# A change to a kernel

A Trainium2 kernel in raw Bass. Each change is traced through the code before it is run; then its result is given, and at the end why.

## The inputs

From the reference program:

~~~python
kernel_name = 'mk_adaln_d1_jaxref_r8_a5ae19'
~~~

The reference program's inputs, by name, type and shape:

~~~text
L0_attn_x: float32 [2, 1024, 128]
L0_attn_in_proj_f: float32 [512, 128]
L0_attn_conv_w_f: float32 [256, 4]
L0_attn_conv_b_f: float32 [256]
L0_attn_x_proj_f: float32 [96, 256]
L0_attn_dt_w_f: float32 [256, 64]
L0_attn_dt_b_f: float32 [256]
L0_attn_A_log_f: float32 [256, 16]
L0_attn_D_f: float32 [256]
L0_attn_out_proj_f: float32 [128, 256]
L0_attn_in_proj_b: float32 [512, 128]
L0_attn_conv_w_b: float32 [256, 4]
L0_attn_conv_b_b: float32 [256]
L0_attn_x_proj_b: float32 [96, 256]
L0_attn_dt_w_b: float32 [256, 64]
L0_attn_dt_b_b: float32 [256]
L0_attn_A_log_b: float32 [256, 16]
L0_attn_D_b: float32 [256]
L0_attn_out_proj_b: float32 [128, 256]
L0_attn_ln_w: float32 [128]
L0_attn_ln_b: float32 [128]
L0_ffn_Wg: float32 [8, 128]
L0_ffn_W1: float32 [8, 128, 512]
L0_ffn_b1: float32 [8, 512]
L0_ffn_W2: float32 [8, 512, 128]
L0_ffn_b2: float32 [8, 128]
L0_c: float32 [2, 128]
L0_wmod: float32 [128, 768]
~~~

## The kernel

This version passes the check below. Parts that the changes do not touch are left out, as marked.

~~~python
import numpy as np
import concourse.bass as bass
from concourse import mybir
from contextlib import ExitStack
NB, L, D = 2, 1024, 128
DI, DS, DC, DR = 256, 16, 4, 64
E, TOPK, F = 8, 64, 512
P = 128
NH = DI // P
NBLK = L // P
CH = 512
NCH = L // CH
BPC = CH // P
XD = DR + 2 * DS
NU = 2 * NB
# ... lines 16 to 19 left out
NPAIR = E // 2
EPS = 1e-5
NBIAS = 2 * NH
WPARTS = [("a_log", 2 * NH * DS), ("dskip", 2 * NH),
          ("in_x", 2 * DI), ("in_z", 2 * DI), ("xproj", 2 * NH * XD), ("outproj", 2 * NH * D),
# ... lines 25 to 31 left out
               + [("DT", j) for j in range(4)] + [("DV", 0), ("DV", 1), ("DU", 2), ("DU", 3)])
LAST_ITEMS = [("YT", j) for j in range(4)] + [("O", j) for j in range(2)]
NORM_ITEMS = [("LT", 0), ("LT", 1), ("LG", 0), ("ST", 0), ("QT", 0), ("QE", 0), ("CT", 0), ("PS", 0)]
NORM_AT = {9: 0, 10: 1, 24: 5, 25: 6}
SCALE_AT, GAIN_AT, ADD_AT, LNX_AT = 12, 14, 16, 31
POW_AT = (10, 25)
NORM_ITEM_AT = {("LT", 0): 1, ("LT", 1): 2, ("LG", 0): 4, ("ST", 0): 8, ("QT", 0): 16, ("QE", 0): 17, ("CT", 0): 25,
                ("PS", 0): 27}
# ... lines 40 to 45 stand in the diff
NPICK = 2 * NR - 1
def parts_of(kind):
    return 4 if kind == "X" else 1 if kind in ("QT", "QE", "CT") else 2
def schedule():
    parts, softplus_at = [[] for _ in range(NT)], [0] * (NU - 1)
    for u in range(NU):
        items = []
        if u + 1 < NU:
# ... lines 54 to 93 left out
ORDER += [(k, j, NU - 1) for k, j in LAST_ITEMS] + [(k, j, 1) for k, j in NORM_ITEMS]
# ... lines 95 to 111 left out
def build_block(nc, x_d, mod_d, wpack_d, bcast_d, dtw_d, w1_d, w2_d, crow_d, out_d):
# ... lines 113 to 116 left out
    ctx = ExitStack()
    with ctx:
        def sb(name, shape):
            return ctx.enter_context(nc.sbuf_tensor(name, shape, fp32))
        def pb(name, shape):
            return ctx.enter_context(nc.psum_tensor(name, shape, fp32))
        def sem(name):
            return ctx.enter_context(nc.semaphore(name))
        x = sb("x", [P, NB, NBLK, D])
        acc = sb("acc", [P, NB, NBLK, D])
        hT = sb("hT", [P, NB, L + 2 * PAD])
        wp = sb("wp", [P, WCOLS])
        bias3 = ctx.enter_context(nc.sbuf_tensor("bias3", [3, 2, NH, P], mybir.dt.bfloat16))
        ones3 = ctx.enter_context(nc.sbuf_tensor("ones3", [3, 1], mybir.dt.bfloat16))
        part16 = ctx.enter_context(nc.sbuf_tensor("part16", [P, 2, NBIAS], mybir.dt.bfloat16))
        part32 = sb("part32", [P, NBIAS, 3])
        lnv = sb("lnv", [P, 2, D])
        dtw = sb("dtw", [DR, 2, DI])
        area1 = sb("area1", [P, 2, 2, NH, L])
        xc = [area1[:, p, 0] for p in range(2)]
        delta = [area1[:, p, 1] for p in range(2)]
# ... lines 138 to 146 left out
        hc = sb("hc", [P, 3, L])
# ... lines 148 to 156 left out
        ident = sb("ident", [P, P])
# ... lines 158 to 160 left out
        g0 = sb("g0", [P, NB, D])
        g1 = sb("g1", [P, NB, D])
        b2g = sb("b2g", [P, NB, E])
        st = sb("st", [P, NB * NBLK, 6])
        mv = sb("mv", [P, NB * NBLK, 2])
        rstd = sb("rstd", [P, NB * NBLK])
        nmr = sb("nmr", [P, NBLK])
        mhalf = sb("mhalf", [P, NB * NBLK])
# ... lines 169 to 174 stand in the diff
        def bank(it):
            n = NUMBER[it]
            if n >= NLAST:
                return [pro, dBu[1]][(n - NLAST) % 2]
            if n < NFIRST:
                return [pro, yT[:, 0, 0:BPC], yT[:, 0, BPC:NBLK], yT[:, 1, 0:BPC], yT[:, 1, BPC:NBLK]][n % 5]
            return pro
        def flat(b):
# ... lines 183 to 220 left out
        item_dve = sem("item_dve")
# ... lines 222 to 245 left out
        lnx_ready = sem("lnx_ready")
# ... lines 247 to 252 left out
        onehot_ready = sem("onehot_ready")
        gathered = sem("gathered")
        ext_ready = sem("ext_ready")
        slogits_ready = sem("slogits_ready")
        slots_shifted = sem("slots_shifted")
        slots_exp = sem("slots_exp")
        eot_ready = sem("eot_ready")
        eo_turned = sem("eo_turned")
# ... lines 261 to 266 stand in the diff
        down_ready = sem("down_ready")
        eo_ready = sem("eo_ready")
        scattered = sem("scattered")
        x2_ready = sem("x2_ready")
        s_w1 = sem("w1_loaded")
        s_w2 = sem("w2_loaded")
        s_out = sem("out_stored")
        def w(name, n=None):
            return wp[:, WAT[name]:WAT[name] + (dict(WPARTS)[name] if n is None else n)]
        def down_bank(q):
            return dBu[0] if q % 2 == 0 else dBu[2]
        def up_bank(q):
            return flat(yT[:, 0, q % 2 * BPC:(q % 2 + 1) * BPC])
# ... lines 280 to 284 left out
        def wait_item(eng, *it):
            if it[0] in BY_ACT:
                eng.wait_ge(item_act, count_of(it, BY_ACT))
            else:
                eng.wait_ge(item_dve, count_of(it, BY_DVE))
# ... lines 290 to 296 left out
        def xh(half):
            return yT[:, half].rearrange("p n t -> p (n t)")
# ... lines 299 to 302 left out
        convrow = hc[:, 0:2, :].rearrange("p a b -> p (a b)")
        convw = convrow.rearrange("p (d k c) -> p d k c", d=2, k=DC)
        gtemp = acc[:, 1, 0:3 * NB, :].rearrange("p n d -> p (n d)").rearrange("p (i s) -> p i s", i=3)
        convc = w("convc").rearrange("p (d h k) -> p d h k", d=2, h=NH)
        th0 = [hs[:, 0, :], hs[:, 2, :]]
        scB = area3[:, 5, 0:NB * P].rearrange("p (b d) -> p b d", b=NB)
        lnw, lnb = lnv[:, 0, :], lnv[:, 1, :]
        modp = area3[:, 4, 0:NB + 6 * D]
# ... lines 311 to 318 stand in the diff
        w2a = wtap[:, :, :, :].rearrange("p a b c -> p (a b c)").rearrange("p (e c h) -> p e c h", e=4, c=FC)
        w2b = hT[:, 0, 0:2 * F].rearrange("p (e c h) -> p e c h", e=2, c=FC)
        w2c = acc[:, 0, :, :].rearrange("p n d -> p (n d)").rearrange("p (e c h) -> p e c h", e=2, c=FC)
        w2s = [w2a[:, e] for e in range(4)] + [w2b[:, e] for e in range(2)] + [w2c[:, e] for e in range(2)]
        lnT = hT[:, :, 0:L]
        exT = hc[:, 2, :].rearrange("p (b s) -> p b s", b=NB)
        hid = hc[:, 1, :].rearrange("p (q i c k) -> p q i c k", q=2, i=2, c=FC)
        smT = xdbl[0:NQ * E, 0:QL]
        smW = xdbl[0:NQ * E, QL:2 * QL]
        best4 = xdbl[0:NQ * E, 2 * QL:2 * QL + TOPK]
        best4T = xdbl[0:TOPK, 2 * QL + TOPK:2 * QL + TOPK + NQ * E]
        fold = xdbl[0:E, 3 * QL:3 * QL + 2 * TOPK]
        foldW = xdbl[0:E, 3 * QL + 2 * TOPK:4 * QL]
        best = xdbl[0:E, 2 * QL:2 * QL + TOPK]
        spread = xdbl[0:E, 0:2 * P].rearrange("p (i s) -> p i s", i=2)
        same = xdbl[0:E, QL:QL + TOPK]
        room = xdbl[0:E, QL + TOPK:QL + TOPK + 1]
        eo = area3[:, 3, :].rearrange("p (b q h) -> p b q h", b=NB, q=NPAIR)
        lnx = pre[:, :, :].rearrange("p b (n d) -> p b n d", n=NBLK)
# ... lines 338 to 344 left out
        posT = th[:, 2 * P:3 * P].rearrange("p (b n e) -> p b n e", n=NBLK, b=NB)
        iotak = sb("iotak", [P, TOPK])
# ... lines 347 to 350 left out
        taken = th[:, 3 * P + NB * NPAIR * E:4 * P].rearrange("p (n e) -> p n e", e=E)
        block = ctx.enter_context(nc.Block())
        @block.sync
        def _(sp):
# ... lines 355 to 362 left out
            sp.dma_start(lnv[:, :, :].rearrange("p a b -> p (a b)"),
                         bcast_d[CONVW_COLS:CONVW_COLS + 2 * D].partition_broadcast(P)).then_inc(s_v, 16)
            for g in range(NG):
# ... lines 366 to 378 left out
                if g + 1 in DIRECT:
                    k = DIRECT.index(g + 1)
# ... lines 381 to 393 left out
        def _(g_):
            g_.memset(ident[:, :], 0.0).then_inc(s_c, 1)
# ... lines 396 to 400 left out
            g_.iota(iotak[:, :], [[1, TOPK]], base=1, channel_multiplier=0,
                    allow_small_or_imprecise_dtypes=True).then_inc(s_c, 1)
            g_.wait_ge(s_c, 7)
            g_.affine_select(out=ident[:, :], in_=ident[:, :], compare_op=ALU.not_equal, fill=1.0, base=0,
# ... lines 405 to 423 left out
            def direct_product(e):
                k, half = DIRECT.index(e // NH), e % NH
# ... lines 426 to 430 left out
            def rstd_pow(b):
                pows[0] += 1
                g_.wait_ge(var_ready, pows[0])
                rs = slice(b * NBLK, (b + 1) * NBLK)
                if b == 0:
                    g_.tensor_scalar(nmr[:, :], mv[:, rs, 0], -1.0, None, ALU.mult).then_inc(eps_added, 1)
                    g_.tensor_scalar(rstd[:, rs], mv[:, rs, 1], EPS, None, ALU.add).then_inc(eps_added, 1)
                    g_.wait_ge(eps_added, 2 * pows[0])
                    g_.tensor_tensor(rstd[:, rs], rstd[:, rs], mhalf[:, rs], ALU.pow).then_inc(pow_done, 1)
                    g_.wait_ge(pow_done, pows[0])
# ... lines 441 to 446 stand in the diff
            def first_add():
                g_.wait_ge(gained, 1)
                g_.tensor_tensor(x[:, 0], x[:, 0], acc[:, 0], ALU.add).then_inc(first_added, 1)
            for e in range(NT):
                g = e // NH
                if product_at(e) is not None:
                    pool_du(product_at(e), e // (DS * NH) + 1)
# ... lines 454 to 460 left out
                if e >= 3:
                    g_.wait_ge(yacc_done, e - 2)
                g_.tensor_tensor(hc[:, e % 3, :], hs[:, e % 3, :], Cb[:, g % 3, :], ALU.mult).then_inc(hc_done, 1)
                t2 = e - NH * DS * (NU - 2)
                if t2 in POW_AT:
                    rstd_pow(0)
                elif t2 == GAIN_AT:
# ... lines 468 to 478 stand in the diff
        def _(act):
            cnt = [0]
            def then_wait(ins):
                cnt[0] += 1
                ins.then_inc(act_step, 1)
                act.wait_ge(act_step, cnt[0])
            act.wait_ge(s_m, 16)
# ... lines 486 to 491 left out
            def modulate(b):
                act.wait_ge(xn_turned, b + 1)
                for c in range(NCH):
                    src = yT[:, 0, c * BPC:(c + 1) * BPC].rearrange("p n t -> p (n t)") if b == 0 else dBu[1 + c][:, :]
# ... lines 496 to 541 left out
            def exp_chunk(e, i):
# ... lines 543 to 546 left out
                nc.scalar.activation(dBu[q % 3][:, :], delta[par][:, half, c * CH:(c + 1) * CH], ACT.Exp,
                                     scale=Aneg[:, dr, half, s:s + 1]).then_inc(da_ready, 1)
            def scale_block(g, n):
                u, s = divmod(g, DS)
                _, _, par = unit(u)
                return nc.scalar.activation(dBuT[:, SCALED.index(g) % 2, n, :], duT[par][:, n, :], ACT.Copy,
                                            scale=bT[:, par, n, s:s + 1])
            def scale_blocks(g, i):
# ... lines 555 to 561 left out
                if SCALED.index(g) >= 2:
                    old = SCALED[SCALED.index(g) - 2]
                    freed = list(chunks(old // DS)).index(c)
# ... lines 565 to 574 left out
            def logits_exp(b):
                wait_item(act, "LG", 0, b)
                rs = slice(b * NBLK, (b + 1) * NBLK)
                nc.scalar.activation(lg[:, rs, :], lg[:, rs, :], ACT.Exp).then_inc(exp_ready, 1)
# ... lines 579 to 598 left out
            for e in range(NT):
# ... lines 600 to 627 left out
                elif e == NH * DS * (NU - 2) + LNX_AT:
                    first_norm(2, lnx, x).then_inc(lnx_ready, 1)
                if e == NH * DS * (NU - 1) + SOFTMAX_AT - 1:
                    logits_exp(0)
            for k, j in LAST_ITEMS:
                item_a(k, j, NU - 1)
            def gathered_tokens(b):
                act.wait_ge(gathered, b + 1)
                nc.scalar.activation(exT[:, b, :], dBu[0][:, :], ACT.Identity,
                                     bias=modT[:, 3, b:b + 1], scale=modT[:, 4, b:b + 1]).then_inc(ext_ready, 1)
            def slots_softmax(b):
                act.wait_ge(slots_shifted, b + 1)
                nc.scalar.activation(slg[:, b], slg[:, b], ACT.Exp).then_inc(slots_exp, 1)
            def keep_turned(b, m):
                q, c = divmod(m, NCH)
                act.wait_ge(turned, b * 2 * NPAIR + m + 1)
                nc.scalar.activation(onehotT[:, b, q, c * BPC:(c + 1) * BPC, :], yT[:, 1, c * BPC:(c + 1) * BPC],
                                     ACT.Copy).then_inc(kept_act, 1)
            def keep_down(b, q):
                act.wait_ge(down_ready, b * NPAIR + q + 1)
                for e in (2 * q, 2 * q + 1):
                    last = nc.scalar.activation(eoT[:, e, :], down_bank(q)[:, e % 2 * TOPK:(e % 2 + 1) * TOPK], ACT.Identity,
                                                bias=b2g[:, b, e:e + 1], scale=modT[:, 5, b:b + 1])
                last.then_inc(eot_ready, 1)
            def hidden(b, q):
                act.wait_ge(up_ready, b * NPAIR + q + 1)
                if q >= 2:
                    act.wait_ge(down_ready, b * NPAIR + q - 1)
                for i in range(2):
                    for c in range(FC):
                        at = (i * FC + c) * TOPK
                        last = nc.scalar.activation(hid[:, q % 2, i, c, :], up_bank(q)[:, at:at + TOPK],
                                                    ACT.Gelu_apprx_tanh, bias=b1c[:, 2 * q + i, c:c + 1])
                last.then_inc(gelu_ready, 1)
            def keep_eo(b, q):
                act.wait_ge(gcol_ready, 1)
                act.wait_ge(eo_turned, b * NPAIR + q + 1)
                nc.scalar.activation(eo[:, b, q, :], down_bank(q)[:, P:2 * P], ACT.Copy,
                                     scale=gcol[:, b, q:q + 1]).then_inc(eo_ready, 1)
# ... lines 667 to 687 stand in the diff
            keep_eo(0, 1)
            keep_down(0, 2)
            keep_down(0, 3)
            keep_eo(0, 2)
            keep_eo(0, 3)
            gathered_tokens(1)
            slots_softmax(1)
            for q in range(NPAIR):
                hidden(1, q)
                keep_turned(1, 2 * q)
        @block.vector
        def _(dve):
            cnt = [0]
            def step(ins):
                cnt[0] += 1
                ins.then_inc(dve_step, 1)
                dve.wait_ge(dve_step, cnt[0])
# ... lines 705 to 715 left out
            def x_norm(b):
                dve.wait_ge(xrstd_ready, b + 1)
                for n in range(NBLK):
                    r = b * NBLK + n
                    last = nc.vector.tensor_scalar(acc[:, b, n, :], x[:, b, n, :], mv[:, r, 0:1], rstd[:, r:r + 1],
                                                   ALU.subtract, ALU.mult)
# ... lines 722 to 727 left out
            for b in range(NB):
                last = nc.vector.tensor_copy(scB[:, b, :], scT[:, 2, b:b + 1].to_broadcast([P, P]))
# ... lines 730 to 758 left out
            def bias_parts():
                dve.wait_ge(scaled_ready, 1)
                step(nc.vector.tensor_copy(part32[:, :, 0], part16[:, 0, :]))
                step(nc.vector.tensor_tensor(part32[:, :, 2], biasc, part32[:, :, 0], ALU.subtract))
                step(nc.vector.tensor_copy(part16[:, 1, :], part32[:, :, 2]))
                step(nc.vector.tensor_copy(part32[:, :, 1], part16[:, 1, :]))
                nc.vector.tensor_tensor(part32[:, :, 2], part32[:, :, 2], part32[:, :, 1],
                                        ALU.subtract).then_inc(parts_ready, 1)
            def keep_gate_rows():
                dve.wait_ge(gab_ready, 1)
                nc.vector.tensor_copy(gtemp[:, 0, :], dBu[0][:, 0:NB * D]).then_inc(gab_kept, 1)
# ... lines 770 to 783 left out
            def other_weights():
# ... lines 785 to 788 left out
                for dr in range(2):
                    for half in range(NH):
                        at = WAT["dskip"] + dr * NH + half
                        last = nc.vector.tensor_scalar(dskip[:, dr, half, :], ident[:, :], wp[:, at:at + 1], None, ALU.mult)
# ... lines 793 to 801 left out
            def gates():
                dve.wait_ge(s_v, 32)
                for b in range(NB):
                    ga = gtemp[:, 0, b * D:(b + 1) * D]
# ... lines 806 to 810 left out
            def add_ln_b(b):
                step(nc.vector.tensor_tensor(x[:, b], x[:, b], g0[:, b:b + 1, :].to_broadcast([P, NBLK, D]), ALU.add))
            def item_v(kind, j, u):
# ... lines 814 to 817 left out
                if kind == "X":
                    dve.wait_ge(tanh_ready, count_of(it, ("X", "Z")))
                    nc.vector.scalar_tensor_tensor(xc[par][:, half, c * CH:(c + 1) * CH], th[:, :], 1.0, src,
                                                   ALU.add, ALU.mult).then_inc(item_dve, 1)
                elif kind == "Z":
                    dve.wait_ge(tanh_ready, count_of(it, ("X", "Z")))
                    nc.vector.scalar_tensor_tensor(gz[par][:, 2 * j:2 * j + 2, :].rearrange("p n d -> p (n d)"),
                                                   Bb[:, 0:CH] if u == NU - 1 else th[:, :], 1.0, src,
                                                   ALU.add, ALU.mult).then_inc(item_dve, 1)
                elif kind == "DV":
                    dve.wait_ge(pro_ready, NUMBER[it] + 1)
                    nc.vector.tensor_copy(duT[par][:, c * BPC:(c + 1) * BPC, half * P:(half + 1) * P],
                                          src.rearrange("p (n d) -> p n d", n=BPC)).then_inc(item_dve, 1)
                elif kind == "BT":
                    dve.wait_ge(pro_ready, NUMBER[it] + 1)
                    nc.vector.tensor_copy(bT[:, par, :, :],
                                          src[:, 0:NBLK * 2 * DS].rearrange("p (n s) -> p n s", n=NBLK)[:, :, 0:DS]
                                          ).then_inc(item_dve, 1)
                elif kind == "LG":
# ... lines 837 to 840 left out
                    nc.vector.tensor_tensor(lg[:, rs, :], logits, lmax[:, rs].unsqueeze(2).to_broadcast([P, NBLK, E]),
                                            ALU.subtract).then_inc(item_dve, 1)
                elif kind == "ST":
                    dve.wait_ge(pro_ready, NUMBER[it] + 1)
                    nc.vector.tensor_copy(smT, src[0:NQ * E, 0:QL]).then_inc(item_dve, 1)
                    wait_item(dve, *it)
                elif kind == "QT":
                    dve.wait_ge(pro_ready, NUMBER[it] + 1)
                    nc.vector.tensor_copy(best4T, src[0:TOPK, 0:NQ * E]).then_inc(item_dve, 1)
                elif kind == "QE":
                    lists = src[0:E, 0:NQ * TOPK].rearrange("p (q k) -> p q k", q=NQ)
# ... lines 852 to 854 left out
                    nc.vector.tensor_tensor(fold.rearrange("p (q k) -> p q k", q=2), lists[:, 0:2, :], others,
                                            ALU.max).then_inc(item_dve, 1)
                    wait_item(dve, *it)
                elif kind == "CT":
                    cuts = src[:, 0:E].unsqueeze(1).to_broadcast([P, NBLK, E])
                    dve.wait_ge(pro_ready, NUMBER[it] + 1)
                    nc.vector.tensor_tensor(marks[:, :, 0, :], sm[:, u], cuts, ALU.is_gt)
                    nc.vector.tensor_tensor(marks[:, :, 1, :], sm[:, u], cuts, ALU.is_equal).then_inc(item_dve, 1)
                elif kind == "PS":
                    counts = src[:, 0:NBLK * 2 * E].rearrange("p (n i e) -> p n i e", n=NBLK, i=2)
                    pos = posT[:, u]
                    dve.wait_ge(pro_ready, NUMBER[it] + 1)
                    step(nc.vector.tensor_copy(rooms[:, :], src[:, NBLK * 2 * E:NBLK * 2 * E + E]))
                    step(nc.vector.tensor_tensor(pos, counts[:, :, 1, :],
                                                 rooms[:, :].unsqueeze(1).to_broadcast([P, NBLK, E]), ALU.min))
                    step(nc.vector.tensor_tensor(taken, counts[:, :, 1, :], pos, ALU.is_equal))
# ... lines 871 to 877 stand in the diff
                    if dr == 0:
                        nc.vector.tensor_copy(dst, src).then_inc(item_dve, 1)
                    else:
                        nc.vector.tensor_tensor(dst, src, dst, ALU.add).then_inc(item_dve, 1)
            def norm_stage(b, stage):
                rows = range(b * NBLK, (b + 1) * NBLK)
                rs = slice(b * NBLK, (b + 1) * NBLK)
# ... lines 885 to 901 left out
                else:
                    dve.wait_ge(rstd_ready, 2 * b + 2)
                    for r in rows:
                        last = nc.vector.tensor_scalar(lnx[:, b, r % NBLK, :], x[:, b, r % NBLK, :], mv[:, r, 0:1],
                                                       rstd[:, r:r + 1], ALU.subtract, ALU.mult)
                    last.then_inc(lnx_ready, 1)
            def scan_chunk(e, i):
# ... lines 909 to 913 left out
                if direct:
                    if i == 0:
                        dve.wait_ge(direct_ready, NH * DIRECT.index(e // NH) + e % NH + 1)
# ... lines 917 to 924 left out
                decay, inflow = dA[:, e % 3, lo:hi], dBu[q % 3][:, :]
# ... lines 926 to 933 left out
            def gate(u, half):
# ... lines 935 to 938 left out
                nc.vector.tensor_tensor(at, yT[:, half], at, ALU.mult).then_inc(gate_done, 1)
            def softmax(b):
# ... lines 941 to 944 left out
                nc.vector.tensor_tensor(sm[:, b], lg[:, rs, :], lsum[:, rs].unsqueeze(2).to_broadcast([P, NBLK, E]),
# ... lines 946 to 962 left out
                else:
                    step(nc.vector.max(row, src))
            def cut_rows(b):
                last = best[:, TOPK - 1:TOPK]
                nc.vector.tensor_copy(spread[:, 0, :], last.to_broadcast([E, P])).then_inc(cut_ready, 1)
                step(nc.vector.tensor_scalar(same, best, last, None, ALU.is_equal))
                step(nc.vector.tensor_reduce(room, same, AX.X, ALU.add))
# ... lines 970 to 980 stand in the diff
                step(nc.vector.tensor_reduce(smax[:, b], slogits, AX.X, ALU.max))
                nc.vector.tensor_tensor(slg[:, b], slogits, smax[:, b].unsqueeze(2).to_broadcast([P, NPAIR, E]),
                                        ALU.subtract).then_inc(slots_shifted, 1)
            def slots_weights(b):
                dve.wait_ge(slots_exp, b + 1)
                step(nc.vector.tensor_reduce(smax[:, b], slg[:, b], AX.X, ALU.add))
                step(nc.vector.reciprocal(smax[:, b], smax[:, b]))
                step(nc.vector.tensor_tensor(gtmp[:, b], slg[:, b], emask[:, :, :], ALU.mult))
                step(nc.vector.tensor_reduce(gcol[:, b], gtmp[:, b], AX.X, ALU.add))
                ins = nc.vector.tensor_tensor(gcol[:, b], gcol[:, b], smax[:, b], ALU.mult)
                if b == 0:
                    ins.then_inc(gcol_ready, 1)
                else:
                    step(ins)
            def add_experts(b):
                for c in range(NCH):
                    dve.wait_ge(scattered, NCH * b + c + 1)
                    ns = slice(c * BPC, (c + 1) * BPC)
                    nc.vector.tensor_tensor(x[:, b, ns, :], yT[:, 0, ns, :], x[:, b, ns, :], ALU.add).then_inc(x2_ready, 1)
# ... lines 1000 to 1050 left out
            def shifted_norm(b):
                rows = range(b * NBLK, (b + 1) * NBLK)
                for r in rows:
                    last = nc.vector.scalar_tensor_tensor(acc[:, b, r % NBLK, :], acc[:, b, r % NBLK, :], mv[:, r, 0:1],
                                                          g1[:, b, :], ALU.subtract, ALU.mult)
# ... lines 1056 to 1066 left out
            build_onehot(0, range(NBLK))
            for k, j in LAST_ITEMS:
                item_v(k, j, NU - 1)
            norm_stage(1, 0)
            norm_stage(1, 1)
            shifted_norm(1)
            add_norm(1)
            norm_stage(1, 5)
# ... lines 1075 to 1086 stand in the diff
                pick_experts(1, k)
            cut_rows(1)
            item_v("CT", 0, 1)
            item_v("PS", 0, 1)
            build_onehot(1, range(NBLK))
            add_experts(0)
            slots_shift(1)
            slots_weights(1)
            def keep_down(b, q):
                dve.wait_ge(down_ready, b * NPAIR + q + 1)
                for e in (2 * q, 2 * q + 1):
                    last = nc.vector.tensor_scalar(eoT[:, e, :], down_bank(q)[:, e % 2 * TOPK:(e % 2 + 1) * TOPK], modT[:, 5, b:b + 1],
                                                   b2g[:, b, e:e + 1], ALU.mult, ALU.add)
                last.then_inc(eot_ready, 1)
# ... lines 1101 to 1104 left out
            for q in range(NPAIR):
                dve.wait_ge(turned, 2 * NPAIR + 2 * q + 2)
                nc.vector.tensor_copy(onehotT[:, 1, q, BPC:NBLK, :], yT[:, 1, BPC:NBLK]).then_inc(kept_dve, 1)
                if q:
                    keep_down(1, q - 1)
                if q >= 2:
                    keep_eo(1, q - 2)
            keep_down(1, NPAIR - 1)
# ... lines 1113 to 1116 left out
        def _(pe):
            def mm(out, lhsT, rhs, start, stop):
                return nc.tensor.matmul(out, lhsT, rhs, start=start, stop=stop, skip_group_check=True)
            def turn(out, in_, start, idn=None):
                return nc.tensor.matmul(out, in_, ident[:, :] if idn is None else idn, start=start, stop=True,
                                        is_transpose=True, skip_group_check=True)
            pe.wait_ge(s_c, 10)
            pe.wait_ge(siluc_ready, 1)
            for j in range(6):
                last = mm(pro[:, NB * j:NB * (j + 1)], wmod[:, j * D:(j + 1) * D], scT[:, 2, :], True, True)
            last.then_inc(mod_ready, 1)
            def turn_xn(b):
                pe.wait_ge(xn_ready, b + 1)
                for n in range(NBLK):
                    dst = yT[:, 0, n, :] if b == 0 else dBu[1 + n // BPC][:, n % BPC * P:(n % BPC + 1) * P]
                    last = turn(dst, acc[:, b, n, :], True)
# ... lines 1133 to 1136 left out
            for half in range(NH):
                for c in range(NCH):
                    last = mm(xh(half)[:, c * CH:(c + 1) * CH], inx[:, 0, half * P:(half + 1) * P],
                              hT[:, 0, PAD + c * CH:PAD + (c + 1) * CH], True, True)
                last.then_inc(xh_ready, 1)
            for b in range(NB):
                last = mm(dBu[0][:, b * D:(b + 1) * D], scB[:, b, :], wmod[:, 2 * D:3 * D], True, True)
            last.then_inc(gab_ready, 1)
            def turn_parts():
                pe.wait_ge(parts_ready, 1)
                pe.wait_ge(modt_ready, 1)
                for k in range(NBIAS):
                    last = turn(pro[0:3, k * P:(k + 1) * P], part32[:, k, :], True)
                last.then_inc(parts_turned, 1)
            def item_t(it, part):
# ... lines 1152 to 1161 left out
                if kind == "X":
                    at = c * CH + (part if dr == 0 else 2 * PAD - part)
                    last = mm(dst, wtap[:, dr, part, half * P:(half + 1) * P], hT[:, b, at:at + CH], part == 0, False)
                    if part == DC - 1:
                        last = mm(dst, bias3[:, dr, half, :], ones3[:, 0:1].to_broadcast([3, CH]), False, True)
                elif kind == "Z":
                    at = PAD + (2 * j + part) * P
                    last = mm(dst[:, part * DI:(part + 1) * DI], hT[:, b, at:at + P], wz[:, dr, :], True, True)
                elif kind == "B":
# ... lines 1171 to 1175 left out
                    last = mm(dst[0:XD, :], xproj[:, dr, part, :], xc[par][:, part, j * CH:(j + 1) * CH],
                              part == 0, part == NH - 1)
                elif kind == "BT":
                    if part == 0:
                        wait_item(pe, "B", 1, u)
                    for n in range(part * BPC, (part + 1) * BPC):
                        last = turn(dst[:, n * 2 * DS:(n + 1) * 2 * DS], xdbl[DR:XD, n * P:(n + 1) * P], True,
                                    ident[DR:XD, DR:XD])
                elif kind == "DT":
                    at = c * CH + part * CH // 2
                    last = mm(dst[:, part * CH // 2:(part + 1) * CH // 2], dtw[:, dr, half * P:(half + 1) * P],
                              xdbl[0:DR, at:at + CH // 2], True, True)
                elif kind in ("DU", "DV"):
                    if part == 0:
                        pe.wait_ge(du_ready, NH * u + half + 1)
                    for i in (2 * part, 2 * part + 1):
                        at = c * CH + i * P
                        last = turn(dst[:, i * P:(i + 1) * P], du[:, half, at:at + P], True)
                elif kind == "YT":
                    if part == 0:
                        pe.wait_ge(gate_done, NH * (u + 1))
                    for i in (2 * part, 2 * part + 1):
                        last = turn(dst[:, i * P:(i + 1) * P], gz[par][:, c * BPC + i, half * P:(half + 1) * P], True)
                elif kind == "LT":
                    if part == 0:
                        pe.wait_ge(lnx_ready, u + 1)
                    for i in (2 * part, 2 * part + 1):
                        last = turn(dst[:, i * P:(i + 1) * P], lnx[:, u, j * BPC + i, :], True)
                elif kind == "LG":
                    if part == 0:
                        wait_item(pe, "LT", 1, u)
                    for n in range(part * BPC, (part + 1) * BPC):
                        last = mm(dst[:, n * E:(n + 1) * E], lnT[:, u, n * P:(n + 1) * P], w("wg"), True, True)
                elif kind == "ST":
                    if part == 0:
                        pe.wait_ge(sm_ready, u + 1)
                    last = turn(dst[0:NQ * E, part * P:(part + 1) * P], sm[:, u, part * NQ:(part + 1) * NQ, :], True)
                elif kind == "QT":
                    pe.wait_ge(quarters_ready, u + 1)
                    last = turn(dst[0:TOPK, 0:NQ * E], best4, True, ident[0:NQ * E, 0:NQ * E])
                elif kind == "QE":
                    wait_item(pe, "QT", 0, u)
                    for q in range(NQ):
                        last = turn(dst[0:E, q * TOPK:(q + 1) * TOPK], best4T[:, q * E:(q + 1) * E], True,
                                    ident[0:TOPK, 0:TOPK])
                elif kind == "CT":
                    pe.wait_ge(cut_ready, u + 1)
                    last = turn(dst[:, 0:E], spread[:, 0, :], True, ident[0:E, 0:E])
                elif kind == "PS":
                    if part == 0:
                        wait_item(pe, "CT", 0, u)
                        pe.wait_ge(upto_ready, 2)
                        mm(dst[:, 0:NBLK * 2 * E], upto[:, :], marks[:, :, :, :].rearrange("p n i e -> p (n i e)"), True, False)
                    lo = (0, 4, NBLK - 1)[part]
                    for n in range(lo, (0, 4, NBLK - 1)[part + 1]):
                        rest = NBLK - 1 - n
                        last = mm(dst[:, (n + 1) * 2 * E:NBLK * 2 * E].rearrange("p (n i) -> p n i", n=rest), ones16[:, :],
                                  marks[:, n:n + 1, :, :].rearrange("p n i e -> p n (i e)").to_broadcast([P, rest, 2 * E]),
                                  False, n == NBLK - 2)
                    if part == 1:
                        pe.wait_ge(room_ready, u + 1)
                        last = turn(dst[:, NBLK * 2 * E:NBLK * 2 * E + E], spread[:, 1, :], True, ident[0:E, 0:E])
                elif kind == "O":
                    if part == 0:
                        wait_item(pe, "YT", 3, u)
                    for i in (2 * part, 2 * part + 1):
                        n = j * BPC + i
                        o = dst[:, i * D:(i + 1) * D]
                        if dr == 0:
                            turn(o, hT[:, b, PAD + n * P:PAD + (n + 1) * P], True)
                        for h in range(NH):
                            last = mm(o, yg[:, h, n * P:(n + 1) * P], outproj[:, dr, h, :],
# ... lines 1248 to 1250 left out
            def dbu_chunk(e, i):
# ... lines 1252 to 1256 left out
                elif half == 0:
                    pe.wait_ge(dbut_ready, max(NCH * SCALED.index(g) - 1, 0) + i + 1)
                if q >= 3:
                    pe.wait_ge(scan_done, q - 2)
                for k in range(BPC):
                    last = turn(dBu[q % 3][:, k * P:(k + 1) * P],
                                dBuT[:, SCALED.index(g) % 2, c * BPC + k, half * P:(half + 1) * P], True)
                last.then_inc(dbu_ready, 1)
            def y_start(u, half):
# ... lines 1266 to 1268 left out
                for n in range(NBLK):
                    mm(yT[:, half, n, :], xc[par][:, half, n * P:(n + 1) * P], dskip[:, dr, half, :],
                       n % BPC == 0, True)
            def y_add(e):
# ... lines 1273 to 1277 left out
                for n in range(NBLK):
                    last = turn(yT[:, half, n, :], hc[:, e % 3, n * P:(n + 1) * P], False)
# ... lines 1280 to 1297 left out
            for e in range(NT):
                u, t = divmod(e, DS * NH)
                for i in range(NCH):
                    if e + 1 < NT and (e + 1) // NH not in DIRECT:
                        dbu_chunk(e + 1, i)
                for p in PARTS[e]:
                    item_t(*p)
                if t in (2, 3):
                    y_start(u, t - 2)
# ... lines 1307 to 1315 stand in the diff
                pe.wait_ge(ext_ready, b + 1)
                for q in range(NPAIR):
# ... lines 1318 to 1323 stand in the diff
                    for c in range(FC):
                        at = (i * FC + c) * TOPK
                        e = 2 * q + i
                        last = mm(up_bank(q)[:, at:at + TOPK], w1s[:, e, c * P:(c + 1) * P],
                                  exT[:, b, e * TOPK:(e + 1) * TOPK], True, True)
                last.then_inc(up_ready, 1)
            def down(b, q):
                pe.wait_ge(gelu_ready, b * NPAIR + q + 1)
                if q == 0:
                    pe.wait_ge(slots_shifted, b + 1)
                if q >= 2:
                    pe.wait_ge(eo_ready, b * NPAIR + q - 1)
                for i in range(2):
                    e = 2 * q + i
                    for c in range(FC):
                        last = mm(down_bank(q)[:, e % 2 * TOPK:(e % 2 + 1) * TOPK], w2s[e][:, c, :], hid[:, q % 2, i, c, :],
                                  c == 0, c == FC - 1)
                last.then_inc(down_ready, 1)
            def turn_onehot(b, m):
                q, c = divmod(m, NCH)
                if b == 0 and m >= 2:
                    pe.wait_ge(kept_act, m - 1)
                elif b == 1 and m < 2:
                    pe.wait_ge(kept_act, 2 * NPAIR)
# ... lines 1348 to 1354 stand in the diff
                last = turn(down_bank(q)[:, P:2 * P], eoT[:, 2 * q:2 * q + 2, :].rearrange("p e k -> p (e k)"), True)
                last.then_inc(eo_turned, 1)
            def experts(b):
                pe.wait_ge(x2_ready, 2)
                for q in range(NPAIR):
                    up(b, q)
                    turn_onehot(b, 2 * q)
                    turn_onehot(b, 2 * q + 1)
                    if q:
                        down(b, q - 1)
                    if q >= 2:
                        turn_eo(b, q - 2)
            def norm_items(items):
                for k, j in items:
                    for part in range(parts_of(k)):
                        item_t((k, j, 1), part)
            def scatter(b, q):
                if q == 0:
                    pe.wait_ge(gelu_ready, (b + 1) * NPAIR)
                    if b == 0:
                        pe.wait_ge(kept_act, 2 * NPAIR)
                    else:
                        pe.wait_ge(kept_act, 3 * NPAIR)
                        pe.wait_ge(kept_dve, NPAIR)
                pe.wait_ge(eo_ready, b * NPAIR + q + 1)
                for n in range(NBLK):
                    last = mm(yT[:, 0, n, :], onehotT[:, b, q, n, :], eo[:, b, q, :], q == 0 and n % BPC == 0,
                              q == NPAIR - 1)
                    if q == NPAIR - 1 and n % BPC == BPC - 1:
                        last.then_inc(scattered, 1)
            y_add(NT - 2)
            y_add(NT - 1)
            for k, j in LAST_ITEMS:
                for part in range(parts_of(k)):
                    item_t((k, j, NU - 1), part)
# ... lines 1390 to 1425 stand in the diff
            down(1, NPAIR - 1)
            scatter(1, 0)
            turn_eo(1, NPAIR - 2)
            scatter(1, 1)
            turn_eo(1, NPAIR - 1)
            scatter(1, 2)
            scatter(1, 3)
def kernel(**inputs):
# ... lines 1434 to 1440 left out
    wpack = np.concatenate(
        both("A_log", halves) + both("D", halves)
# ... lines 1443 to 1455 left out
    out = nc.dram_tensor("out", (NB, L, D), mybir.dt.float32, kind="ExternalOutput").ap()
# ... lines 1457 to 1459 left out
~~~

## The check

Each version is built for the chip and then run in the instruction-level simulator with its race detector on. The run must end, and the outputs must be finite and agree with the reference within bounds. A version can fail by a data race, a semaphore race, a deadlock, NaN or inf, wrong values, a read of memory that it has not written, or a refusal by the build. The simulator fills memory that was never written with NaN and refuses most reads of bytes that still belong to an earlier tile.

## Change 1, to the kernel above

~~~diff
--- before.py
+++ after.py
@@ -40,6 +40,7 @@
 SOFTMAX_AT = 7
 LAST_GATES_AT = 11
 QUARTERS_AT, EXPERTS_AT, CUT_AT = 10, 19, 24
+SPLIT_AT = (8, 12, 15, 18)
 NQ = 4
 QL = L // NQ
 NR = TOPK // 8
@@ -169,6 +170,9 @@
         upto = ctx.enter_context(nc.sbuf_tensor("upto", [P, P], mybir.dt.bfloat16))
         ones16 = ctx.enter_context(nc.sbuf_tensor("ones16", [P, P], mybir.dt.bfloat16))
         marks = ctx.enter_context(nc.sbuf_tensor("marks", [P, NBLK, 2, E], mybir.dt.bfloat16))
+        ident16 = ctx.enter_context(nc.sbuf_tensor("ident16", [P, P], mybir.dt.bfloat16))
+        iota16 = ctx.enter_context(nc.sbuf_tensor("iota16", [P, TOPK], mybir.dt.bfloat16))
+        pos16 = ctx.enter_context(nc.sbuf_tensor("pos16", [P, NB, NBLK, E], mybir.dt.bfloat16))
         yT = pb("yT", [P, NH, NBLK, P])
         dBu = [pb(f"dBu{i}", [P, CH]) for i in range(3)]
         pro = pb("pro", [P, CH])
@@ -261,6 +265,9 @@
         gcol_ready = sem("gcol_ready")
         up_ready = sem("up_ready")
         gelu_ready = sem("gelu_ready")
+        small_ready = sem("ident16_and_iota16_ready")
+        split_step = sem("first_lnx_split_step")
+        split_ready = sem("lnx_parts_ready")
         turned = sem("onehot_turned")
         kept_act = sem("onehot_kept_act")
         kept_dve = sem("onehot_kept_dve")
@@ -311,8 +318,11 @@
         cT, wmod = modp[:, 0:NB], modp[:, NB:NB + 6 * D]
         biasc = w("bias", NBIAS)
         b1c = w("b1").rearrange("p (e c) -> p e c", e=E)
-        onehot = area1[:, :, :, :, :].rearrange("p a b c d -> p (a b c d)").rearrange(
-            "p (b n s) -> p b n s", b=NB, n=NBLK)
+        def as16(b, k):
+            return area1[:, b, k].rearrange("p h l -> p (h l)").bitcast(mybir.dt.bfloat16)
+        onehot = [as16(b, 0).rearrange("p (n s) -> p n s", n=NBLK) for b in range(NB)]
+        lnx16 = [as16(b, 1)[:, 0:3 * NBLK * D].rearrange("p (i n d) -> p i n d", i=3, n=NBLK) for b in range(NB)]
+        rest = [area1[:, b, 0, 0, :].rearrange("p (n d) -> p n d", n=NBLK) for b in range(NB)]
         onehotT = area2[:, :, :, :, :].rearrange("p a b c d -> p (a b c d)").rearrange(
             "p (b q n t) -> p b q n t", b=NB, q=NPAIR, n=NBLK)
         w1s = dBuT[:, :, :, :].rearrange("p a b c -> p (a b c)").rearrange("p (e f) -> p e f", e=E)
@@ -441,6 +451,19 @@
                     g_.tensor_tensor(nmr[:, :], nmr[:, :], rstd[:, rs], ALU.mult).then_inc(rstd_ready, 1)
                 else:
                     g_.tensor_tensor(rstd[:, rs], rstd[:, rs], mhalf[:, rs], ALU.pow).then_inc(rstd_ready, 1)
+            def split_lnx(k):
+                if k == 0:
+                    g_.wait_ge(lnx_ready, 1)
+                    g_.tensor_copy(lnx16[0][:, 0], lnx[:, 0]).then_inc(split_step, 1)
+                elif k == 1:
+                    g_.wait_ge(split_step, 1)
+                    g_.tensor_tensor(rest[0], lnx[:, 0], lnx16[0][:, 0], ALU.subtract).then_inc(split_step, 1)
+                elif k == 2:
+                    g_.wait_ge(split_step, 2)
+                    g_.tensor_copy(lnx16[0][:, 1], rest[0]).then_inc(split_step, 1)
+                else:
+                    g_.wait_ge(split_step, 3)
+                    g_.tensor_tensor(lnx16[0][:, 2], rest[0], lnx16[0][:, 1], ALU.subtract).then_inc(split_ready, 1)
             def first_gain():
                 g_.wait_ge(first_scaled, 1)
                 g_.tensor_tensor(acc[:, 0], acc[:, 0], g1[:, 0:1, :].to_broadcast([P, NBLK, D]), ALU.mult).then_inc(gained, 1)
@@ -468,11 +491,15 @@
                     first_gain()
                 elif t2 == ADD_AT:
                     first_add()
+                elif t2 - NH * DS in SPLIT_AT:
+                    split_lnx(SPLIT_AT.index(t2 - NH * DS))
                 if e == 0:
                     g_.memset(ones16[:, :], 1.0).then_inc(upto_ready, 1)
                     g_.wait_ge(upto_ready, 1)
                     g_.affine_select(out=upto[:, :], in_=ones16[:, :], compare_op=ALU.is_ge, fill=0.0, base=0,
                                      pattern=[[1, P]], channel_multiplier=-1).then_inc(upto_ready, 1)
+                    g_.tensor_copy(ident16[:, :], ident[:, :]).then_inc(small_ready, 1)
+                    g_.tensor_copy(iota16[:, :], iotak[:, :]).then_inc(small_ready, 1)
             for n in range(2):
                 rstd_pow(1)
         @block.scalar
@@ -667,21 +694,21 @@
             gathered_tokens(0)
             keep_turned(0, 0)
             keep_turned(0, 1)
-            slots_softmax(0)
             hidden(0, 0)
             keep_turned(0, 2)
             keep_turned(0, 3)
+            hidden(0, 1)
+            keep_turned(0, 4)
+            keep_turned(0, 5)
             for k, j in NORM_ITEMS[0:2]:
                 item_a(k, j, 1)
             nc.scalar.preload_act_table(ACT.Exp)
-            keep_turned(0, 4)
-            keep_turned(0, 5)
-            logits_exp(1)
-            hidden(0, 1)
-            keep_down(0, 0)
-            hidden(0, 2)
             keep_turned(0, 6)
             keep_turned(0, 7)
+            slots_softmax(0)
+            logits_exp(1)
+            hidden(0, 2)
+            keep_down(0, 0)
             keep_down(0, 1)
             keep_eo(0, 0)
             hidden(0, 3)
@@ -871,7 +898,7 @@
                     nc.vector.tensor_tensor(pos, counts[:, :, 0, :], pos, ALU.add)
                     step(nc.vector.tensor_tensor(taken, marks[:, :, 1, :], taken, ALU.mult))
                     step(nc.vector.tensor_tensor(taken, marks[:, :, 0, :], taken, ALU.add))
-                    nc.vector.tensor_tensor(pos, pos, taken, ALU.mult).then_inc(item_dve, 1)
+                    nc.vector.tensor_tensor(pos16[:, u], pos, taken, ALU.mult).then_inc(item_dve, 1)
                 elif kind == "O":
                     dst = acc[:, b, j * BPC:(j + 1) * BPC, :].rearrange("p n d -> p (n d)")
                     dve.wait_ge(pro_ready, NUMBER[it] + 1)
@@ -970,11 +997,20 @@
                 nc.vector.tensor_copy(spread[:, 1, :], room.to_broadcast([E, P])).then_inc(room_ready, 1)
             def build_onehot(b, ns):
                 wait_item(dve, "PS", 0, b)
+                dve.wait_ge(small_ready, 2)
+                dve.wait_ge(split_ready, b + 1)
                 for n in ns:
-                    nc.vector.tensor_tensor(onehot[:, b, n, :].rearrange("p (e k) -> p e k", e=E),
-                                            posT[:, b, n, :].unsqueeze(2).to_broadcast([P, E, TOPK]),
-                                            iotak[:, :].unsqueeze(1).to_broadcast([P, E, TOPK]),
+                    nc.vector.tensor_tensor(onehot[b][:, n, :].rearrange("p (e k) -> p e k", e=E),
+                                            pos16[:, b, n, :].unsqueeze(2).to_broadcast([P, E, TOPK]),
+                                            iota16[:, :].unsqueeze(1).to_broadcast([P, E, TOPK]),
                                             ALU.is_equal).then_inc(onehot_ready, 1)
+            def split_second():
+                dve.wait_ge(lnx_ready, 2)
+                step(nc.vector.tensor_copy(lnx16[1][:, 0], lnx[:, 1]))
+                step(nc.vector.tensor_tensor(rest[1], lnx[:, 1], lnx16[1][:, 0], ALU.subtract))
+                step(nc.vector.tensor_copy(lnx16[1][:, 1], rest[1]))
+            def split_last():
+                nc.vector.tensor_tensor(lnx16[1][:, 2], rest[1], lnx16[1][:, 1], ALU.subtract).then_inc(split_ready, 1)
             def slots_shift(b):
                 slogits = dBu[0][:, 0:NPAIR * E].rearrange("p (q e) -> p q e", e=E)
                 dve.wait_ge(slogits_ready, b + 1)
@@ -1075,12 +1111,14 @@
             norm_stage(1, 6)
             slots_shift(0)
             norm_stage(1, 7)
-            slots_weights(0)
+            split_second()
             item_v("LG", 0, 1)
             softmax(1)
+            slots_weights(0)
             item_v("ST", 0, 1)
             for k in range(NPICK):
                 pick_quarters(1, k)
+            split_last()
             item_v("QT", 0, 1)
             item_v("QE", 0, 1)
             for k in range(NPICK):
@@ -1307,9 +1345,12 @@
                 if e >= 2:
                     y_add(e - 2)
             def gather(b, ns):
+                pe.wait_ge(split_ready, b + 1)
                 for n in ns:
                     pe.wait_ge(onehot_ready, b * NBLK + n + 1)
-                    last = mm(dBu[0][:, :], lnx[:, b, n, :], onehot[:, b, n, :], n == 0, n == NBLK - 1)
+                    for i in range(3):
+                        last = mm(dBu[0][:, :], lnx16[b][:, i, n, :], onehot[b][:, n, :], n == 0 and i == 0,
+                                  n == NBLK - 1 and i == 2)
                 if n == NBLK - 1:
                     last.then_inc(gathered, 1)
             def slot_logits(b):
@@ -1318,6 +1359,7 @@
                     last = mm(dBu[0][:, q * E:(q + 1) * E], exT[:, b, q * P:(q + 1) * P], w("wg"), True, True)
                 last.then_inc(slogits_ready, 1)
             def up(b, q):
+                pe.wait_ge(ext_ready, b + 1)
                 if q >= 2:
                     pe.wait_ge(gelu_ready, b * NPAIR + q - 1)
                 for i in range(2):
@@ -1348,7 +1390,7 @@
                 elif b == 1:
                     pe.wait_ge(kept_dve if c else kept_act, (0 if c else 2 * NPAIR) + m // 2)
                 for n in range(c * BPC, (c + 1) * BPC):
-                    last = turn(yT[:, 1, n, :], onehot[:, b, n, q * P:(q + 1) * P], True)
+                    last = mm(yT[:, 1, n, :], onehot[b][:, n, q * P:(q + 1) * P], ident16[:, :], True, True)
                 last.then_inc(turned, 1)
             def turn_eo(b, q):
                 pe.wait_ge(eot_ready, b * NPAIR + q + 1)
@@ -1390,36 +1432,36 @@
             gather(0, range(NBLK))
             turn_onehot(0, 0)
             turn_onehot(0, 1)
-            slot_logits(0)
             pe.wait_ge(s_w1, 16)
             up(0, 0)
             turn_onehot(0, 2)
             turn_onehot(0, 3)
+            slot_logits(0)
             up(0, 1)
-            norm_items(NORM_ITEMS[0:2])
             turn_onehot(0, 4)
             turn_onehot(0, 5)
+            up(0, 2)
+            norm_items(NORM_ITEMS[0:2])
+            turn_onehot(0, 6)
+            turn_onehot(0, 7)
             norm_items(NORM_ITEMS[2:3])
             pe.wait_ge(s_w2, 48)
             down(0, 0)
             norm_items(NORM_ITEMS[3:4])
-            up(0, 2)
             down(0, 1)
-            turn_onehot(0, 6)
-            turn_onehot(0, 7)
+            up(0, 3)
             turn_eo(0, 0)
-            up(0, 3)
-            norm_items(NORM_ITEMS[4:5])
             turn_eo(0, 1)
-            norm_items(NORM_ITEMS[5:6])
             down(0, 2)
+            down(0, 3)
+            norm_items(NORM_ITEMS[4:6])
+            turn_eo(0, 2)
             scatter(0, 0)
-            down(0, 3)
-            turn_eo(0, 2)
+            scatter(0, 1)
             turn_eo(0, 3)
+            scatter(0, 2)
             norm_items(NORM_ITEMS[6:])
-            for q in range(1, NPAIR):
-                scatter(0, q)
+            scatter(0, 3)
             gather(1, range(NBLK))
             slot_logits(1)
             experts(1)
~~~

### Trace

1. The hunks in order.
 - Constant `SPLIT_AT = (8, 12, 15, 18)`.
 - New SBUF tensors `ident16`, `iota16`, `pos16` (256 + 128 + 256 bytes per partition).
 - Three new semaphores: `small_ready`, `split_step`, `split_ready`.
 - Views of `area1`: bf16 `onehot[b]` on `[:, b, 0]`, bf16 `lnx16[b]` on `[:, b, 1]`, fp32 `rest[b]` on `[:, b, 0, 0]`.
 - Pool: `split_lnx(k)` and its calls, plus the two small copies at e == 0.
 - ACT tail reordered.
 - DVE: PS result goes to `pos16`; `build_onehot` has two more waits; `split_second` and `split_last` are added; `slots_weights(0)` moves later.
 - PE: `gather` does three bf16 matmuls per block; `up` waits on `ext_ready`; `turn_onehot` is a plain matmul by `ident16`; the tail is reordered.

2. Shapes. `area1[:, b, k]` is NH*L = 2048 fp32, so 4096 bf16. `onehot[b]` needs 8 * 512 = 4096, exact. `lnx16[b]` takes 3 * 8 * 128 = 3072 of 4096. `rest[b]` is 1024 fp32, equal to 8 * 128. It overlays the first half of `onehot[b]`, so that overlap needs an order (step 5). SBUF grows by 640 bytes; the total cannot be formed.

3. When does Pool write `area1[:, 0]`? `t2 = e - 64`, and `t2 - 32` in (8, 12, 15, 18) gives e = 104, 108, 111, 114, all in unit 3. None equals POW 10/25, GAIN 14 or ADD 16, so no branch is shadowed. Could unit 2 still read `xc[0]` or `delta[0]`, taking units to alternate par (`unit` is left out)? Before e = 104 Pool passes `g_.wait_ge(yacc_done, e - 2)`, that is 102. PE runs `y_start(2, ...)` at e = 66, 67, long before. The exps of unit 2 feed scans already consumed by those y_adds. No unit 4 is prepared. Unit 2's use is closed by that wait.

4. Pool's own chain. k = 0 waits `lnx_ready` 1, raised by ACT at e = 95 through `first_norm(2, lnx, x)`. k = 1, 2, 3 wait `split_step` 1, 2, 2+1. The increments come from k = 0, 1, 2, so 3 is reached. The Trainium skill warns only of cross-core reads on Pool; here each core reads its own partitions and waits are present too. Could `lnx_ready` 1 be met by DVE's increment? `norm_stage(1, 7)` comes after `build_onehot(0)`, which waits `split_ready` 1, so it is later.

5. `rest` against `onehot`. For b = 0, the last reader of `rest[0]` carries `.then_inc(split_ready, 1)` and DVE does `dve.wait_ge(split_ready, b + 1)` before writing. For b = 1, `split_last` reads `rest[1]` unstepped, yet `build_onehot(1)` waits 2. DVE increments only after having seen 1, so value 1 is Pool's and value 2 needs both. `split_second` steps each of its three instructions, so `split_last` reads finished data. It writes `area1[:, 1]` after all LAST_ITEMS; the reads of `xc[1]` and `delta[1]` in unit 3 are done.

6. Small tensors. Is `ident` finished when Pool copies it? The left-out lines hold the remaining `s_c` increments, but at e == 0 Pool has just multiplied `hs[:, 0]`, the result of a scan fed through PE, and PE began with `pe.wait_ge(s_c, 10)`. `iotak` precedes `g_.wait_ge(s_c, 7)`. DVE waits `small_ready` 2, and PE reads `ident16` only after `onehot_ready`, which follows that wait.

7. Values. `pos16` rounds counts above 256, but the match is against 1..64 and nothing above 64 rounds down into that range; 1..64 are exact in bf16. The multiply by `taken` reads `pos` after two stepped instructions issued behind its add. Three bf16 parts carry about 24 mantissa bits and the one-hot factor is 0 or 1, so the sum is near fp32.

8. PSUM flags in `gather`. 24 matmuls into `dBu[0]`: start only at n == 0, i == 0; stop at n == 7, i == 2. One 512-column bank, one group. In `turn_onehot` each block has start True on a disjoint 128 columns; clearing bits leaves data intact, and nothing accumulates. bf16 operands with fp32 output are legal, and `onehot.T @ I` is the transpose. `PS` in `item_t` assigns a local `rest`; it is local to that function and harms no closure.

9. PE and ACT tails, b = 0. T0, T1, then `up(0,0)` waits ext 1, given by `gathered_tokens(0)`. T2 and T3 need kept 1, 2, from the ACT keeps placed before `hidden(0,0)`. `slot_logits` needs ext 1; `up(0,1)`; T4, T5 need kept 3, 4; `up(0,2)` needs gelu 1 (bank 0 read). LT needs `lnx_ready` 2: DVE passes `slots_shift(0)` because slogits is already issued. T6, T7 need kept 5, 6, done by ACT before its LT items. LG follows LT 1.

10. `down(0,0)` needs gelu 1 and shifted 1, both available; it also protects `dBu[0]` from the logits read. ACT then runs `slots_softmax(0)`, `logits_exp(1)` (LG from DVE after `split_second`), and `hidden(0,2)` with up 3, down 1. ST needs `sm_ready` 2 from softmax, which needs `exp_ready`: met, since `logits_exp(1)` precedes `hidden(0,2)`. `down(0,1)` needs gelu 2; `up(0,3)` gelu 2.

11. `turn_eo(0,0)`, `turn_eo(0,1)` need eot 1, 2: both `keep_down`s stand before `keep_eo(0,0)` on ACT, so no cycle. `keep_eo(0,0)` needs `gcol_ready`, from `slots_weights(0)`, which needs only `slots_exp` 1 and sits before ST on DVE. `down(0,2)` needs gelu 3, eo 1. `down(0,3)` needs gelu 4 and eo 2: `hidden(0,3)` has up 4 and down 2, then `keep_eo(0,1)`. Then QT and QE need DVE work only. `turn_eo(0,2)` eot 3; `scatter(0,0)` gelu 4, kept 8; `scatter(0,1)` eo 2; `turn_eo(0,3)` eot 4; `scatter(0,2)` eo 3; CT, PS; `scatter(0,3)` eo 4. All close.

12. PSUM hazards in the new order. Norm items keep their numbering order and use `pro` and `dBu[1]`; downs use `dBu[0]` and `dBu[2]`. Scatters use `yT[:, 0]` after all four gelus, and nothing else writes those banks between scatters. `gather(1)` overwrites `dBu[0]` after `scatter(0,3)` has waited eo 4, so its last reader is done. In `experts(1)`, `ext_ready` 2 was already waited by `slot_logits(1)`.

13. Left out: the places of `sm`, `slg`, `gtmp` and `lg`, and the SP waits. An alias with the now earlier written `area1` bytes, or with the later `slots_weights(0)`, cannot be read off; no printed line shows one.

14. No fault is found in the printed lines. The riskiest new access is Pool's early write of `lnx16[0]` and `rest[0]` in unit 3, closed by `g_.wait_ge(yacc_done, e - 2)`, with the overlay closed by `dve.wait_ge(split_ready, b + 1)`. The forecast is a pass, with residual doubt over the unseen aliases.

Verdict before the run: it passes the check (chance of passing: 85 in 100).

### Result

The version passed the check. It also gave the right result on a Trainium2 chip.

## Why change 1 passed

A near version failed with a data race:

~~~text
RaceCondition: Single-core race (core 0)
WRITE(hc) without proper synchronization with prior op READ(hc) which is PE instruction #2561, but this WRITE is only synchronized with PE instructions through #2549.
Prior Instruction I-6925 :  PE Matmult out=[dt.float32@yT_set+192:[[2048, 128], [1, 64]]] in=[dt.float32@hc_set+2048:[[3072, 128], [1, 64]], dt.float32@dBuT_set+384:[[4096, 128], [1, 128]]] start_tensor_calc=True stop_tensor_calc=True tile_size=(128, 128) tile_position=(0, 0) 
[cut]
~~~

From that version to this one:

~~~diff
--- before.py
+++ after.py
@@ -1360,4 +1360,5 @@
                 last.then_inc(slogits_ready, 1)
             def up(b, q):
+                pe.wait_ge(ext_ready, b + 1)
                 if q >= 2:
                     pe.wait_ge(gelu_ready, b * NPAIR + q - 1)
~~~

The easiest place to break is the move of `slot_logits(0)` behind `up(0, 0)`. Before the change, `pe.wait_ge(ext_ready, b + 1)` in `slot_logits(0)` stood ahead of every read of `exT` by `up`, so `up` needed no wait of its own. Now `up(0, 0)` comes first, and the same wait placed inside `up` keeps it behind `gathered_tokens(0)`, the ACT write that raises `ext_ready`.

The near version lacks only that line. Its message names a PE read at `hc_set+2048` with 64 columns, weights at `dBuT_set+384` and output at `yT_set+192`. `exT` is `hc[:, 2, :]`, which starts at element 2048. This is the matmul of `up(0, 0)` with i = 0, c = 3: `at` is 192 and the `w1s` columns start at 384.

The write is likely `gathered_tokens(0)`. Its wait on `gathered` covers PE only through the end of `gather(0, ...)`. Four matmuls of `turn_onehot(0, 0)`, four of `turn_onehot(0, 1)` and four of `up(0, 0)` make 12, the distance from #2549 to #2561.

The rule comes from the code and the message: where no barrier stands between them, a PE read of what ACT has written needs a wait on ACT's increment, or on one of an engine that has itself waited for ACT's, directly or through other engines. For b = 1, `slot_logits(1)` still waits before `experts(1)`.

The trace in hindsight. The forecast was right. Step 9 decided it: "`up(0,0)` waits ext 1, given by `gathered_tokens(0)`". It closed the risk without saying that the move of `slot_logits(0)` made the wait necessary, and step 14 ranked Pool's early write of `lnx16[0]` and `rest[0]` as riskier.

Step 3's unit alternation, step 6's ready `ident` and step 13's aliases rested on left-out lines. The pass shows no race or wrong value from them in the simulator, and the separate chip run gave the right result.

To carry over. When a reordering moves a block that held a wait behind other readers of the same buffer on that engine, check that the first reader in the new order has its own wait on the writer's semaphore.
